# A change to a kernel

A Trainium2 kernel in raw Bass. Each change is traced through the code before it is run; then its result is given, and at the end why.

## The inputs

The reference program's inputs, by name, type and shape:

~~~text
x: float32 [32, 64, 512]
ctx_4096: float32 [32, 64, 512]
fside_Bx32xSxS2_0: float32 [32, 32, 64, 64]
mask_BxSxS2_bk0: bool [32, 64, 64]
g_xattn: float32 [1]
g_ffn: float32 [1]
L0_xattn_Wq: float32 [512, 4096]
L0_xattn_Wk: float32 [512, 4096]
L0_xattn_Wv: float32 [512, 4096]
L0_xattn_Wo: float32 [4096, 512]
L0_ffn_c1_w: float32 [16, 512]
L0_ffn_c2_w: float32 [1792, 16]
L0_ffn_w1: float32 [1792, 512]
L0_ffn_w2t: float32 [1792, 512]
~~~

## The kernel

This version passes the check below. Parts that the changes do not touch are left out, as marked.

~~~python
from contextlib import ExitStack
import numpy as np
import concourse.bass as bass
from concourse import mybir
F32 = mybir.dt.float32
F32R = mybir.dt.float32r
BF16 = mybir.dt.bfloat16
U8 = mybir.dt.uint8
ALU = mybir.AluOpType
ACT = mybir.ActivationFunctionType
AX = mybir.AxisListType
B, S, D, H, DH = 32, 64, 512, 32, 128
INTER, SPARSITY, RANK = 1792, 32, 16
P = 128
PAIRS = B * S // P
HALVES = 2
PPH = PAIRS // HALVES
HTOK = PPH * P
HPG = 2
GROUPS = H // HPG
GC = HPG * DH
ITERS = HALVES * GROUPS
CH = D // P
TB = 512
NTB = HTOK // TB
OUTS = 12
HUS = 2 * OUTS // PPH
PIECE = 1024
RAW = 3
XR = 3
SCALE = float(np.float32(1.0) / np.sqrt(np.float32(DH)))
EPS = 1e-5
MASKED = -1e37
IC = INTER // P
NBLK = INTER // SPARSITY
IB = [(0, 512), (512, 512), (1024, 512), (1536, 256)]
TGRP = [(0, 4), (4, 4), (8, 4), (12, 2)]
X2R = 5
FU = 256
SLOTS = ITERS * PPH
FIRST_SLOT = -PPH
POOL_CONSTS = 4 + SPARSITY
def pieces():
    start = [("wk", 0, PIECE)] + [("ctx", c, PIECE) for c in range(CH)] + [("wv", 0, PIECE)]
    out = [(*q, FIRST_SLOT - 1, "act", "dve") for q in start]
    for s in range(FIRST_SLOT, SLOTS):
        it, i = divmod(s, PPH)
        for at, kind, nxt in ((1, "wq", 1), (4, "wo", 1), (3, "wk", 2), (6, "wv", 2)):
            if i == at and it + nxt < ITERS:
                out.append((kind, it + nxt, PIECE, s, "dve", "pool"))
        if s in (xn_base(1) - 2, xn_base(1) - 1):
            c = CH + 2 * (s - xn_base(1) + 2)
            out += [("ctx", c, PIECE, s, "dve", "dve"), ("ctx", c + 1, PIECE, s, "dve", "dve")]
        if it == ITERS - 1 and i == 0:
            out += [("c1", 0, CH * P, s, "dve", "pool"), ("c2", 0, PIECE, s, "dve", "dve"),
                    ("c2", 1, INTER - PIECE, s, "dve", "dve")]
        if it == ITERS - 1 and 1 <= i < 5:
            out += [("w1", n, PIECE, s, "dve", "dve" if n % 2 else "pool")
                    for n in range(2 * i - 2, min(2 * i, 7))]
    out += [("w2", n, PIECE, SLOTS + 3, "dve", "pool") for n in range(7)]
    return out
def ffn_uses():
    turn = [0, 0]
    def two(base, i, use):
        turn[i] += 1
        return (use, base + (turn[i] - 1) % 2)
    out = [two(0, 0, ("x", 0)), two(0, 0, ("x", 1)), two(0, 0, ("t", 0))]
    out += [two(0, 0, ("sel", 0, k)) for k in range(4)]
    out += [two(0, 0, ("h", 0, k)) for k in range(4)]
    for j in range(PAIRS):
        for k in range(4):
            if j == 0:
                out.append((("sel", 1, k), 2 + k % 2))
            if j and k == 0:
                out.append((("out", j - 1), 6))
            out.append(two(4, 1, ("ht", j, k)))
            if j % 2 == 0 and j + 3 < PAIRS and k == 1:
                out += [two(4, 1, ("x", j + 2)), two(4, 1, ("x", j + 3))]
        if j % 2 == 0 and j + 3 < PAIRS:
            out.append((("t", j // 2 + 1), 7))
        for k in range(4):
            if j + 1 < PAIRS:
                out.append((("h", j + 1, k), k % 2))
            if j + 2 < PAIRS:
                out.append((("sel", j + 2, k), 2 + k % 2))
    out.append((("out", PAIRS - 1), 6))
    return out
def xn_base(half):
    return PPH * (GROUPS * half - 1)
def x_tiles():
    out = []
    for s in range(FIRST_SLOT - 1, SLOTS + 3):
        for half in range(HALVES):
            j = s - xn_base(half)
            if 0 <= j < 4:
                out += [("ln", PPH * half + 2 * j, s), ("ln", PPH * half + 2 * j + 1, s)]
            p = s - 3 - PPH * (GROUPS * (half + 1) - 1)
            if 0 <= p < PPH:
                out.append(("res", PPH * half + p, s))
    return out
def psw_uses():
    out = []
    for s in range(FIRST_SLOT, SLOTS + 2):
        if 0 <= s - 2 < SLOTS:
            out.append(("wo", s - 2))
        for half in range(HALVES):
            j = s - xn_base(half)
            if 0 <= j < 4:
                out += [("xn", PPH * half + 2 * j), ("xn", PPH * half + 2 * j + 1)]
    return out
def build(nc, x, ctx_t, bias, mask, gates, wq, wk, wv, wo, c1, c2, w1, w2, out):
    PIECES = pieces()
    piece_no = {(q[0], q[1]): n for n, q in enumerate(PIECES)}
    F_USES = ffn_uses()
# ... lines 115 to 120 left out
    XT = x_tiles()
    xt_no = {(k, t): n for n, (k, t, _) in enumerate(XT)}
    PSW = psw_uses()
    psw_no = {u: n for n, u in enumerate(PSW)}
    n_psw = len(PSW)
    LN_TILES = PAIRS
    x1_dram = nc.dram_tensor("x1_between_halves", [PAIRS, P, D], F32, kind="Internal").ap()
    with ExitStack() as whole:
        def sb(stack, name, shape, dt):
            return stack.enter_context(nc.sbuf_tensor(name, shape, dt))
        def sem(name):
            return whole.enter_context(nc.semaphore(name))
        bank = [whole.enter_context(nc.psum_tensor(f"bank{i}", [P, 512], F32)) for i in range(8)]
        ident = sb(whole, "ident", [P, P], F32)
        raw = [sb(whole, f"raw{i}", [P, PIECE], F32) for i in range(RAW)]
# ... lines 136 to 144 left out
        with ExitStack() as st:
            xnt = [sb(st, f"xnt_{n}", [P, CH, HTOK], F32R) for n in ("hi", "lo")]
            ctxt = [sb(st, f"ctxt_{n}", [P, CH, HTOK], F32R) for n in ("hi", "lo")]
            wkvq = {k: [sb(st, f"{k}_{n}", [P, CH, GC], F32R) for n in ("hi", "lo")]
                    for k in ("wk", "wv", "wq")}
            kt, v, bias_in = [None] * 2, [None] * 2, [None] * 2
            for i in range(2):
                kt[i] = sb(st, f"kt{i}", [P, HPG, HTOK], F32)
                v[i] = sb(st, f"v{i}", [P, PPH, GC], F32)
                bias_in[i] = sb(st, f"bias_in{i}", [P, PPH, HPG * S], F32)
            qt = sb(st, "qt", [P, HPG, HTOK], F32)
            acc = sb(st, "attn_sum", [P, PPH, D], F32)
            wo_s = [[sb(st, f"wo{i}_{n}", [P, HPG, D], F32R) for n in ("hi", "lo")] for i in range(2)]
            cxo = [[sb(st, f"attn_t{i}_{n}", [P, HPG, P], F32R) for n in ("hi", "lo")] for i in range(2)]
            mask_in = sb(st, "mask_in", [P, PAIRS, S], U8)
            mask_add = sb(st, "mask_add", [P, PAIRS, S], BF16)
            valid = sb(st, "row_has_key", [P, PAIRS], F32)
            bm = [sb(st, f"bias_mask{i}", [P, HPG, S], F32) for i in range(2)]
            sc = [sb(st, f"scores{i}", [P, HPG, S], F32) for i in range(2)]
            ex = [sb(st, f"exp{i}", [P, HPG, S], F32) for i in range(2)]
            negmax = [sb(st, f"negmax{i}", [P, HPG], F32) for i in range(2)]
            rsum = [sb(st, f"rowsum{i}", [P, HPG], F32) for i in range(2)]
            rinv = [sb(st, f"rowinv{i}", [P, HPG], F32) for i in range(2)]
            pb = [sb(st, f"probs_blockdiag{i}", [P, HPG, P], F32) for i in range(2)]
            pt = [sb(st, f"probs_t{i}", [P, HPG, P], F32) for i in range(2)]
            xt = [sb(st, f"x_tile{i}", [P, D], F32) for i in range(XR)]
        with ExitStack() as st:
            w1s = [sb(st, f"w1_{n}", [P, CH * INTER], F32R) for n in ("hi", "lo")]
            c1s = [sb(st, f"c1_{n}", [P, CH, P], F32R) for n in ("hi", "lo")]
            c2s = sb(st, "c2_stacked", [P, INTER], F32R)
            xft, ts, x2 = [None] * 2, [None] * 2, [None] * X2R
            def per_unit(i):
                xft[i] = [sb(st, f"xft{i}_{n}", [P, CH, FU], F32R) for n in ("hi", "lo")]
                ts[i] = sb(st, f"low_rank_stacked{i}", [P, FU], F32R)
                x2[2 * i:2 * i + 2] = [sb(st, f"x1_tile{n}", [P, D], F32) for n in (2 * i, 2 * i + 1)]
# ... lines 180 to 190 left out
        raw_in = [sem(f"dma_raw{i}") for i in range(RAW)]
# ... lines 192 to 196 left out
        x1_out = [sem(f"dma_x1_store{i}") for i in range(PPH)]
        out_sem = [sem(f"dma_out{i}") for i in range(X2R)]
        pe_proj = sem("pe_proj")
        pe_score = sem("pe_score")
# ... lines 201 to 211 left out
        act_hi = sem("act_hi")
# ... lines 213 to 244 left out
        block = whole.enter_context(nc.Block())
        def wait(eng, s, n):
            if n > 0:
                eng.wait_ge(s, n)
        def ring(eng, sems, n):
            eng.wait_ge(sems[n % len(sems)], 16 * (n // len(sems) + 1))
        def dest(kind, i):
            if kind == "ctx":
                return ctxt[0][:, i % CH, :], ctxt[1][:, i % CH, :]
            if kind in wkvq:
                return [t[:, :, :].rearrange("p a b -> p (a b)") for t in wkvq[kind]]
            if kind == "wo":
                return [t[:, :, :].rearrange("p a b -> p (a b)") for t in wo_s[i % 2]]
            if kind == "w1":
                return [t[:, i * PIECE:(i + 1) * PIECE] for t in w1s]
            if kind == "w2":
                return w2s[:, i, 0, :], w2s[:, i, 1, :]
            if kind == "c1":
                return [t[:, :, :].rearrange("p a b -> p (a b)") for t in c1s]
            a = i * PIECE
            b = min(a + PIECE, INTER)
            return c2s[:, a:b], c2s[:, a:b]
        def source(kind, i):
            if kind == "ctx":
                return ctx_t[i // CH, i % CH]
            if kind in ("wk", "wv", "wq", "wo"):
                return {"wk": wk, "wv": wv, "wq": wq, "wo": wo}[kind][i % GROUPS]
            if kind == "c1":
                return c1
            t = {"w1": w1, "w2": w2, "c2": c2}[kind]
            return t[:, i * PIECE:min((i + 1) * PIECE, t.shape[1])]
        def wait_dest_free(eng, kind, i):
            if kind == "ctx" and i >= CH:
                wait(eng, pe_proj, OUTS * (GROUPS - 1) + 8)
            if kind in wkvq:
                wait(eng, pe_proj, OUTS * (i - 1) + {"wk": 4, "wv": 8, "wq": 12}[kind])
            if kind == "wo" and i >= 2:
                wait(eng, pe_psw, psw_no[("wo", PPH * (i - 1) - 1)] + 1)
            if kind == "c1":
                wait_early_free(eng)
            if kind == "w2" and i == 0:
                wait_late_free(eng)
        hi_sem = {"dve": dve_hi, "act": act_hi}
        lo_sem = {"dve": dve_lo, "pool": pool_lo}
        def pieces_to(n, column):
            return sum(q[column] == PIECES[n][column] for q in PIECES[:n + 1])
        def wait_hi(eng, n):
            wait(eng, hi_sem[PIECES[n][4]], pieces_to(n, 4))
        def wait_split(eng, n):
            wait(eng, lo_sem[PIECES[n][5]], pieces_to(n, 5))
        def wait_bank_free(eng, use):
            b = f_before[use]
            if b is None:
                bk = f_bank[use]
                wait(eng, (act_proj, act_proj, dve_s, dve_s, act_pt, dve_clo, dve_psw, dve_psw)[bk],
                     (OUTS * ITERS, OUTS * ITERS, SLOTS, SLOTS, SLOTS, SLOTS, n_psw, n_psw)[bk])
            elif b[0] in ("x", "t", "out"):
                wait(eng, {"x": dve_fx, "t": dve_t, "out": dve_o}[b[0]], b[1] + 1)
            else:
                wait(eng, {"sel": act_i, "h": dve_hm, "ht": dve_hl}[b[0]], 4 * b[1] + b[2] + 1)
        def wait_early_free(eng):
            wait(eng, pe_proj, OUTS * ITERS)
            wait(eng, pe_score, PPH * (ITERS - 1))
            wait(eng, pe_pv, PPH * (ITERS - 1))
            wait(eng, pool_bm, PPH * (ITERS - 1))
        def wait_late_free(eng):
            wait(eng, pe_psw, n_psw)
            wait(eng, dve_acc, PAIRS)
            for q in x1_out:
                eng.wait_ge(q, 16 * HALVES)
        @block.sync
        def _(sp):
            todo = []
            def add(slot, order, f):
                todo.append((slot, order, len(todo), f))
            def load_piece(n):
                kind, i, cols = PIECES[n][:3]
                if n >= RAW:
                    wait_split(sp, n - RAW)
                sp.dma_start(raw[n % RAW][:, 0:cols], source(kind, i)).then_inc(raw_in[n % RAW], 16)
            def load_x(n):
                kind, t, _ = XT[n]
                if n >= XR:
                    k0, t0, _ = XT[n - XR]
                    if k0 == "ln":
                        wait(sp, dve_xn, t0 + 1)
                    else:
                        wait(sp, dve_acc, t0 + 1)
                sp.dma_start(xt[n % XR][:, :], x[t]).then_inc(xt_in[n % XR], 16)
            def load_bias(it):
                wait(sp, pool_bm, PPH * (it - 1))
                sp.dma_start(bias_in[it % 2][:, :, :], bias[it]).then_inc(bias_sem[it % 2], 16)
            def store_x1(t):
                wait(sp, dve_acc, t + 1)
                sp.dma_start(x1_dram[t], acc[:, t % PPH, :]).then_inc(x1_out[t % PPH], 16)
            def load_x2(t):
                if t >= X2R:
                    sp.wait_ge(out_sem[t % X2R], 16 * (t // X2R))
                elif t < 2:
                    wait_early_free(sp)
                elif t == 2:
                    wait_late_free(sp)
                sp.wait_ge(x1_out[t % PPH], 16 * (t // PPH + 1))
                sp.dma_start(x2[t % X2R][:, :], x1_dram[t]).then_inc(x2_in[t % X2R], 16)
            for t in range(2):
                add(PPH * (ITERS - 1), -1, lambda t=t: load_x2(t))
            for t in range(2, X2R):
                add(SLOTS + 3, -1, lambda t=t: load_x2(t))
            add(-97, 0, lambda: sp.dma_start(mask_in[:, :, :], mask).then_inc(mask_sem, 16))
            for n in range(len(PIECES)):
                add(PIECES[n - RAW][3] if n >= RAW else -99, 0, lambda n=n: load_piece(n))
            for n in range(len(XT)):
                add(XT[n - XR][2] if n >= XR else -98, 1, lambda n=n: load_x(n))
            for it in range(ITERS):
# ... lines 359 to 363 left out
            for item in todo[:2 * RAW]:
                item[3]()
            sp.dma_start(gate_in[:, :], gates).then_inc(gate_sem, 16)
            for item in todo[2 * RAW:]:
                item[3]()
            for t in range(PAIRS):
                wait(sp, dve_o, t + 1)
                sp.dma_start(out[t], x2[t % X2R][:, :]).then_inc(out_sem[t % X2R], 16)
                if t + X2R < PAIRS:
                    load_x2(t + X2R)
            for k in range(X2R):
                sp.wait_ge(out_sem[k], 16 * len(range(k, PAIRS, X2R)))
            for k in range(PPH):
                sp.wait_ge(x1_out[k], 16 * HALVES)
        @block.gpsimd
        def _(pool):
            pool.memset(ident[:, :], 0.0).then_inc(pool_own, 1)
            for i in range(2):
                pool.memset(pb[i][:, :, :], 0.0).then_inc(pool_c, 1)
            pool.memset(minus_half[:, :], -0.5).then_inc(pool_c, 1)
            for t in range(SPARSITY):
                pool.memset(rank_w[:, t:t + 1], float(SPARSITY - t)).then_inc(pool_c, 1)
            wait(pool, pool_own, 1)
            pool.affine_select(out=ident[:, :], in_=ident[:, :], compare_op=ALU.not_equal, fill=1.0,
                               base=0, pattern=[[-1, P]], channel_multiplier=1).then_inc(pool_c, 1)
            own = [1]
            def do_rstd(n):
                wait(pool, dve_stat, n + 1)
                wait(pool, dve_xn, n - 1)
                pool.tensor_scalar(veps[n % 2][:, :], mv[n % 2][:, 1:2], EPS, None, ALU.add)\
                    .then_inc(pool_own, 1)
                own[0] += 1
                wait(pool, pool_own, own[0])
                pool.tensor_tensor(rstd[n % 2][:, :], veps[n % 2][:, :], minus_half[:, :], ALU.pow)\
                    .then_inc(pool_rstd, 1)
            def do_bm(s):
                it, p = divmod(s, PPH)
                if s == 0:
                    wait(pool, dve_mask, 2)
                if p == 0:
                    ring(pool, bias_sem, it)
                wait(pool, dve_s, s - 1)
                tile = PPH * (it // GROUPS) + p
                pool.tensor_tensor(
                    bm[s % 2][:, :, :], bias_in[it % 2][:, p, :].rearrange("p (h k) -> p h k", h=HPG),
                    mask_add[:, tile, :].unsqueeze(1).broadcast_to([P, HPG, S]), ALU.add)\
                    .then_inc(pool_bm, 1)
            def do_lo(n):
                kind, i, cols = PIECES[n][:3]
                hi, lo = dest(kind, i)
                wait_hi(pool, n)
                pool.tensor_tensor(lo, raw[n % RAW][:, 0:cols], hi.bitcast(F32), ALU.subtract)\
                    .then_inc(pool_lo, 1)
            def rank(t):
                wait(pool, dve_e, t + 1)
                pool.tensor_tensor(is_max[:, :, :], is_max[:, :, :],
                                   rank_w[:, :].unsqueeze(1).broadcast_to([P, NBLK, SPARSITY]), ALU.mult)\
                    .then_inc(pool_e, 1)
            n = 0
            for s in range(FIRST_SLOT - 1, SLOTS + 4):
# ... lines 424 to 427 left out
                    do_rstd(LN_TILES)
                    do_rstd(LN_TILES + 1)
                if 0 <= s + 1 < SLOTS:
                    do_bm(s + 1)
                if s == SLOTS - 3:
                    rank(0)
                if s == SLOTS + 3:
                    do_rstd(LN_TILES + 2)
                    do_rstd(LN_TILES + 3)
                while n < len(PIECES) and PIECES[n][3] == s:
                    if PIECES[n][5] == "pool":
                        do_lo(n)
                    n += 1
                    if s == SLOTS + 3 and n == len(PIECES) - 4:
                        rank(1)
            for j in range(PAIRS):
                if j % 2 and j + 4 < PAIRS:
                    do_rstd(LN_TILES + j + 3)
                    do_rstd(LN_TILES + j + 4)
                if j + 2 < PAIRS:
                    rank(j + 2)
        @block.scalar
        def _(act):
            for n, (kind, i, cols, _, by, _) in enumerate(PIECES):
                if by == "act":
                    ring(act, raw_in, n)
                    act.activation(dest(kind, i)[0], raw[n % RAW][:, 0:cols], ACT.Copy).then_inc(act_hi, 1)
            act.wait_ge(gate_sem, 16)
            act.activation(gate[:, :], gate_in[:, :], ACT.Tanh).then_inc(act_gate, 1)
            def evac(n):
                it, k = divmod(n, OUTS)
                wait(act, pe_proj, n + 1)
                b = bank[n % 2][:, :]
                if k < 4:
                    tb, h = divmod(k, HPG)
                    wait(act, pe_score, PPH * (it - 1))
                    o = kt[it % 2][:, h, tb * TB:(tb + 1) * TB]
                elif k < 8:
                    j = k - 4
                    wait(act, pe_pv, PPH * (it - 1))
                    o = v[it % 2][:, 2 * j:2 * j + 2, :].rearrange("p a b -> p (a b)")
                else:
                    tb, h = divmod(k - 8, HPG)
                    wait(act, pe_score, PPH * (it - 1) + (tb + 1) * (TB // P))
                    o = qt[:, h, tb * TB:(tb + 1) * TB]
                act.activation(o, b, ACT.Copy).then_inc(act_proj, 1)
            def exps(s):
                wait(act, dve_max, s + 1)
                wait(act, dve_p, s - 1)
                for h in range(HPG):
                    last = act.activation(ex[s % 2][:, h, :], sc[s % 2][:, h, :], ACT.Exp,
                                          bias=negmax[s % 2][:, h:h + 1], scale=1.0,
                                          accum_out=rsum[s % 2][:, h:h + 1])
                last.then_inc(act_exp, 1)
            def probs_t(s):
                wait(act, pe_pt, s + 1)
                wait(act, pe_pv, s - 1)
                act.activation(pt[s % 2][:, :, :].rearrange("p a b -> p (a b)"), bank[4][:, 0:HPG * P],
                               ACT.Copy).then_inc(act_pt, 1)
            def chi(s):
                wait(act, pe_pv, s + 1)
                if s >= 2:
                    wait(act, pe_psw, psw_no[("wo", s - 2)] + 1)
                act.activation(cxo[s % 2][0][:, :, :].rearrange("p a b -> p (a b)"),
                               bank[5][:, 0:HPG * P], ACT.Copy).then_inc(act_chi, 1)
            def xhi(t):
                n = psw_no[("xn", t)]
                wait(act, pe_psw, n + 1)
                if t >= PPH:
                    wait(act, pe_proj, OUTS * GROUPS)
                p = t % PPH
                act.activation(xnt[0][:, :, p * P:(p + 1) * P],
                               bank[6 + n % 2][:, :].rearrange("p (c t) -> p c t", c=CH),
                               ACT.Copy).then_inc(act_xhi, 1)
            def fx_hi(t):
                wait(act, pe_x, t + 1)
                wait(act, pe_h, 4 * (2 * (t // 2) - 2))
                u, a = divmod(t, 2)
                act.activation(xft[u % 2][0][:, :, a * P:(a + 1) * P],
                               bank[f_bank[("x", t)]][:, :].rearrange("p (c t) -> p c t", c=CH),
                               ACT.Copy).then_inc(act_fx, 1)
            def sel(t, k):
                wait(act, dve_e, t)
                a, w = IB[k]
                wait(act, pe_i, 4 * t + k + 1)
                act.activation(pick[:, a:a + w], bank[f_bank[("sel", t, k)]][:, 0:w], ACT.Copy)\
                    .then_inc(act_i, 1)
            def ht_hi(t, k):
                a, w = TGRP[k]
                wait(act, pe_ht, 4 * t + k + 1)
                if t:
                    wait(act, pe_ou, 4 * (t - 1) + k + 1)
                act.activation(hmt[0][:, a:a + w, :].rearrange("p a b -> p (a b)"),
                               bank[f_bank[("ht", t, k)]][:, 0:w * P], ACT.Copy).then_inc(act_h, 1)
            for s in range(FIRST_SLOT, SLOTS + 2):
                it, i = divmod(s, PPH)
# ... lines 524 to 548 left out
                    chi(s - 1)
                if done[2] is not None:
                    evac(done[2])
                if s == SLOTS - PPH + 3:
                    sel(0, 2)
                    sel(0, 3)
            wait_late_free(act)
            for j in range(PAIRS):
                for k in range(4):
                    if j == 0:
                        sel(1, k)
                    ht_hi(j, k)
                    if j % 2 == 0 and j + 3 < PAIRS and k == 1:
                        fx_hi(j + 2)
                        fx_hi(j + 3)
                for k in range(4):
                    if j + 2 < PAIRS:
                        sel(j + 2, k)
        @block.vector
        def _(dve):
            step = [0]
            def link(ins):
                step[0] += 1
                ins.then_inc(dve_step, 1)
                return step[0]
            def after(n):
                dve.wait_ge(dve_step, n)
            def masks():
                dve.wait_ge(mask_sem, 16)
                dve.tensor_scalar(mask_add[:, :, :], mask_in[:, :, :], -MASKED, MASKED, ALU.mult, ALU.add)\
                    .then_inc(dve_mask, 1)
                dve.tensor_reduce(valid[:, :], mask_in[:, :, :], AX.X, ALU.max).then_inc(dve_mask, 1)
            def split(n):
                kind, i, cols, _, by_hi, by_lo = PIECES[n]
                hi, lo = dest(kind, i)
                r = raw[n % RAW][:, 0:cols]
                if by_hi == "dve":
                    wait_dest_free(dve, kind, i)
                    ring(dve, raw_in, n)
                    dve.tensor_copy(hi, r).then_inc(dve_hi, 1)
                if by_lo == "dve":
                    wait_hi(dve, n)
                    if kind != "c2":
                        dve.tensor_tensor(lo, r, hi.bitcast(F32), ALU.subtract).then_inc(dve_lo, 1)
                        return
                    for q in (32, 96):
                        rows = slice(q, q + 32)
                        last = dve.tensor_tensor(lo[rows], r[rows], hi[rows].bitcast(F32), ALU.subtract)
                    last.then_inc(dve_lo, 1)
            def ln_stats(n, src):
                wait(dve, dve_xn, n - 1)
                wait(dve, pool_rstd, n - 1)
                a = link(dve.bn_stats(stats[n % 2][:, :], src))
                after(a)
                dve.bn_aggr(mv[n % 2][:, :], stats[n % 2][:, :]).then_inc(dve_stat, 1)
            def ln_norm(n, src, transposed, k):
                wait(dve, pool_rstd, n + 1)
                wait(dve, transposed, k)
                dve.tensor_scalar(xn[n % 2][:, :], src, mv[n % 2][:, 0:1], rstd[n % 2][:, :],
                                  ALU.subtract, ALU.mult).then_inc(dve_xn, 1)
            def scores(s):
                wait(dve, pe_score, s + 1)
                wait(dve, pool_bm, s + 1)
                wait(dve, act_exp, s - 1)
                dve.scalar_tensor_tensor(out=sc[s % 2][:, :, :],
                                         in0=bank[2 + s % 2][:, 0:HPG * S].rearrange("p (h k) -> p h k", h=HPG),
                                         scalar=SCALE, in1=bm[s % 2][:, :, :],
                                         op0=ALU.mult, op1=ALU.add).then_inc(dve_s, 1)
                wait(dve, dve_s, s + 1)
                dve.tensor_reduce(negmax[s % 2][:, :], sc[s % 2][:, :, :], AX.X, ALU.max, negate=True)\
                    .then_inc(dve_max, 1)
# ... lines 620 to 633 left out
            def clo(s):
                wait(dve, act_chi, s + 1)
                hi, lo = (t[:, :, :].rearrange("p a b -> p (a b)") for t in cxo[s % 2])
                dve.tensor_tensor(lo, bank[5][:, 0:HPG * P], hi.bitcast(F32), ALU.subtract)\
                    .then_inc(dve_clo, 1)
# ... lines 639 to 657 left out
            def xlo(t):
                n = psw_no[("xn", t)]
                p = t % PPH
                wait(dve, act_xhi, t + 1)
                dve.tensor_tensor(xnt[1][:, :, p * P:(p + 1) * P],
                                  bank[6 + n % 2][:, :].rearrange("p (c t) -> p c t", c=CH),
                                  xnt[0][:, :, p * P:(p + 1) * P].bitcast(F32), ALU.subtract)\
                    .then_inc(dve_psw, 1)
            L = LN_TILES
            def f_ln(ts_):
                for t in ts_:
                    ring(dve, x2_in, t)
                    ln_stats(L + t, x2[t % X2R][:, :])
                for t in ts_:
                    if t >= 2:
                        ln_norm(L + t, x2[t % X2R][:, :], pe_x, t - 1)
                    else:
                        ln_norm(L + t, x2[t % X2R][:, :], pe_psw, psw_no[("xn", PAIRS - 2 + t)] + 1)
            def fx_lo(t):
                u, a = divmod(t, 2)
                wait(dve, act_fx, t + 1)
                dve.tensor_tensor(xft[u % 2][1][:, :, a * P:(a + 1) * P],
                                  bank[f_bank[("x", t)]][:, :].rearrange("p (c t) -> p c t", c=CH),
                                  xft[u % 2][0][:, :, a * P:(a + 1) * P].bitcast(F32), ALU.subtract)\
                    .then_inc(dve_fx, 1)
            def low_rank(u):
                wait(dve, pe_t, u + 1)
                wait(dve, pe_i, 4 * 2 * (u - 1))
                b = bank[f_bank[("t", u)]]
                a = link(dve.tensor_copy(ts[u % 2][:, :], b[:, 0:FU]))
                after(a)
                dve.tensor_tensor(ts[u % 2][64:128, :], b[64:128, 0:FU],
                                  ts[u % 2][64:128, :].bitcast(F32), ALU.subtract).then_inc(dve_t, 1)
            blk = pick[:, :].rearrange("p (n k) -> p n k", k=SPARSITY)
            mx_done = [0]
            def block_max(t, k):
                a, w = IB[k]
                wait(dve, act_i, 4 * t + k + 1)
                mx_done[0] = link(dve.tensor_reduce(
                    m1[:, a // SPARSITY:(a + w) // SPARSITY],
                    blk[:, a // SPARSITY:(a + w) // SPARSITY, :], AX.X, ALU.max))
            def mark_max(t):
                after(mx_done[0])
                wait(dve, dve_oh, t)
                dve.tensor_tensor(is_max[:, :, :], blk, m1[:, :].unsqueeze(2).broadcast_to([P, NBLK, SPARSITY]),
                                  ALU.is_equal).then_inc(dve_e, 1)
            def block_rank(t):
                wait(dve, pool_e, t + 1)
                mx_done[0] = link(dve.tensor_reduce(m2[:, :], is_max[:, :, :], AX.X, ALU.max))
            def first_max(t):
                after(mx_done[0])
                wait(dve, dve_hm, 4 * (t - 1))
                dve.tensor_tensor(first[t % 2][:, :, :], is_max[:, :, :],
                                  m2[:, :].unsqueeze(2).broadcast_to([P, NBLK, SPARSITY]),
                                  ALU.is_equal).then_inc(dve_oh, 1)
            def pick_h(t, k):
                a, w = IB[k]
                wait(dve, pe_h, 4 * t + k + 1)
                wait(dve, dve_oh, t + 1)
                wait(dve, pe_ht, 4 * (t - 1) + 4)
                dve.scalar_tensor_tensor(
                    out=hm[:, a:a + w], in0=bank[f_bank[("h", t, k)]][:, 0:w], scalar=0.0,
                    in1=first[t % 2][:, :, :].rearrange("p a b -> p (a b)")[:, a:a + w],
                    op0=ALU.max, op1=ALU.mult).then_inc(dve_hm, 1)
            def ht_lo(t, k):
                a, w = TGRP[k]
                wait(dve, act_h, 4 * t + k + 1)
                hi, lo = (x[:, a:a + w, :].rearrange("p a b -> p (a b)") for x in hmt)
                dve.tensor_tensor(lo, bank[f_bank[("ht", t, k)]][:, 0:w * P], hi.bitcast(F32), ALU.subtract)\
                    .then_inc(dve_hl, 1)
            def finish(t):
                wait(dve, pe_ou, 4 * t + 4)
                dve.scalar_tensor_tensor(out=x2[t % X2R][:, :], in0=bank[6][:, :], scalar=gate[:, 1:2],
                                         in1=x2[t % X2R][:, :], op0=ALU.mult, op1=ALU.add)\
                    .then_inc(dve_o, 1)
            n = 0
            for s in range(FIRST_SLOT - 1, SLOTS + 4):
# ... lines 735 to 770 left out
                if s == FIRST_SLOT + 4:
                    masks()
                if 0 <= s - 1 < SLOTS:
                    clo(s - 1)
                if early == 0:
                    f_ln((0, 1))
                if early == 4:
                    for k in range(4):
                        block_max(0, k)
                    mark_max(0)
                if early == 5:
                    block_rank(0)
                    first_max(0)
            f_ln((2, 3))
            for j in range(PAIRS):
                nxt = j + 1 < PAIRS
                prep = j % 2 == 0 and j + 3 < PAIRS
                if j == 0:
                    for k in range(4):
                        block_max(1, k)
                        ht_lo(0, k)
                        if k == 1:
                            fx_lo(2)
                            fx_lo(3)
                        if k == 3:
                            mark_max(1)
                    low_rank(1)
                    while n < len(PIECES):
                        split(n)
                        n += 1
                    block_rank(1)
                    first_max(1)
                else:
                    ht_lo(j, 0)
                    if nxt:
                        block_rank(j + 1)
                    ht_lo(j, 1)
                    if nxt:
                        first_max(j + 1)
                    if prep:
                        fx_lo(j + 2)
                        fx_lo(j + 3)
                    ht_lo(j, 2)
                    if prep:
                        low_rank(j // 2 + 1)
                    ht_lo(j, 3)
                    finish(j - 1)
                for k in range(4):
                    if nxt:
                        pick_h(j + 1, k)
                    if j + 2 < PAIRS:
                        block_max(j + 2, k)
                    if k == 2 and j % 2 and j + 4 < PAIRS:
                        f_ln((j + 3, j + 4))
                if j + 2 < PAIRS:
                    mark_max(j + 2)
            finish(PAIRS - 1)
        @block.tensor
        def _(pe):
            def three(o, a, b, first_mm, last_mm):
                pe.matmul(o, a[0], b[0], start=first_mm, stop=False)
                pe.matmul(o, a[0], b[1], start=False, stop=False)
                return pe.matmul(o, a[1], b[0], start=False, stop=last_mm)
            def hi_lo(ts_, *idx):
                return [t[idx] for t in ts_]
# ... lines 836 to 864 left out
            def scores(s):
                it, p = divmod(s, PPH)
                if p == 0:
                    wait(pe, act_proj, OUTS * (it + 1))
                wait(pe, dve_s, s - 1)
                for q in range(2):
                    cols = slice(p * P + q * S, p * P + (q + 1) * S)
                    for h in range(HPG):
                        mm = pe.matmul(bank[2 + s % 2][q * S:(q + 1) * S, h * S:(h + 1) * S],
                                       qt[:, h, cols], kt[it % 2][:, h, cols], start=True, stop=True)
                mm.then_inc(pe_score, 1)
            def probs_t(s):
                wait(pe, dve_p, s + 1)
                wait(pe, act_pt, s)
                for h in range(HPG):
                    mm = pe.transpose(bank[4][:, h * P:(h + 1) * P], pb[s % 2][:, h, :], ident[:, :])
                mm.then_inc(pe_pt, 1)
            def attend(s):
                it, p = divmod(s, PPH)
                wait(pe, act_pt, s + 1)
                wait(pe, dve_clo, s)
                for h in range(HPG):
                    mm = pe.matmul(bank[5][:, h * P:(h + 1) * P], v[it % 2][:, p, h * DH:(h + 1) * DH],
                                   pt[s % 2][:, h, :], start=True, stop=True)
                mm.then_inc(pe_pv, 1)
            def project_out(s):
                it = s // PPH
                n = psw_no[("wo", s)]
                wait(pe, dve_psw, n - 1)
                if s % PPH == 0:
                    wait_split(pe, piece_no[("wo", it)])
                wait(pe, dve_clo, s + 1)
                for h in range(HPG):
                    mm = three(bank[6 + n % 2][:, :], hi_lo(cxo[s % 2], full, h, full),
                               hi_lo(wo_s[it % 2], full, h, full), h == 0, h == HPG - 1)
                mm.then_inc(pe_psw, 1)
            def transpose_x(t):
                n = psw_no[("xn", t)]
                wait(pe, dve_psw, n - 1)
                wait(pe, dve_xn, t + 1)
                for c in range(CH):
                    mm = pe.transpose(bank[6 + n % 2][:, c * P:(c + 1) * P], xn[t % 2][:, c * P:(c + 1) * P],
                                      ident[:, :])
                mm.then_inc(pe_psw, 1)
            def f_transpose_x(t):
                wait_bank_free(pe, ("x", t))
                wait(pe, dve_xn, LN_TILES + t + 1)
                for c in range(CH):
                    mm = pe.transpose(bank[f_bank[("x", t)]][:, c * P:(c + 1) * P],
                                      xn[t % 2][:, c * P:(c + 1) * P], ident[:, :])
                mm.then_inc(pe_x, 1)
            def low_rank(u):
                wait_bank_free(pe, ("t", u))
                wait(pe, dve_fx, 2 * u + 2)
                if u == 0:
                    wait_split(pe, piece_no[("c1", 0)])
                for c in range(CH):
                    mm = three(bank[f_bank[("t", u)]][:, 0:FU], hi_lo(c1s, full, c, full),
                               hi_lo(xft[u % 2], full, c, full), c == 0, c == CH - 1)
                mm.then_inc(pe_t, 1)
            def selector(t, k):
                u, a = divmod(t, 2)
                wait_bank_free(pe, ("sel", t, k))
                wait(pe, dve_t, u + 1)
                if t == 0 and k == 0:
                    wait_split(pe, piece_no[("c2", 1)])
                c0, w = IB[k]
                pe.matmul(bank[f_bank[("sel", t, k)]][:, 0:w], ts[u % 2][:, a * P:(a + 1) * P],
                          c2s[:, c0:c0 + w], start=True, stop=True).then_inc(pe_i, 1)
            def hidden(t, k, cs):
                u, a = divmod(t, 2)
                c0, w = IB[k]
                if cs[0] == 0:
                    wait_bank_free(pe, ("h", t, k))
                    wait(pe, dve_fx, t + 1)
                    if t == 0:
                        for n in range(c0 * CH // PIECE, (c0 + w) * CH // PIECE):
                            wait_split(pe, piece_no[("w1", n)])
                for c in cs:
                    col = c0 * CH + c * w
# ... lines 945 to 949 left out
            def transpose_h(t, k):
                a, w = TGRP[k]
                wait_bank_free(pe, ("ht", t, k))
                wait(pe, dve_hm, 4 * t + k + 1)
                for c in range(a, a + w):
                    mm = pe.transpose(bank[f_bank[("ht", t, k)]][:, (c - a) * P:(c - a + 1) * P],
                                      hm[:, c * P:(c + 1) * P], ident[:, :])
                mm.then_inc(pe_ht, 1)
            def output(t, k):
                a, w = TGRP[k]
                if k == 0:
                    wait_bank_free(pe, ("out", t))
                wait(pe, dve_hl, 4 * t + k + 1)
                if t == 0:
                    for n in range(a // 2, (a + w + 1) // 2):
                        wait_split(pe, piece_no[("w2", n)])
                for c in range(a, a + w):
                    o = (c % 2) * D
                    wh, wl = (w2s[:, c // 2, q, o:o + D] for q in range(2))
                    mm = three(bank[6][:, :], hi_lo(hmt, full, c, full), (wh, wl), c == 0, c == IC - 1)
                mm.then_inc(pe_ou, 1)
            def filler(i, u):
                if i == 1 and u:
                    f_transpose_x(u - 1)
                if i == 2 and u == 1:
                    low_rank(0)
                if i == 3 and u:
                    selector(0, 2 * u - 2)
                    selector(0, 2 * u - 1)
                if i >= 4:
                    hidden(0, i - 4, ((0,), (1, 2), (3,))[u])
# ... lines 981 to 1001 left out
                    j = s - xn_base(half)
                    if 0 <= j < 4:
                        transpose_x(PPH * half + 2 * j)
                        transpose_x(PPH * half + 2 * j + 1)
            for j in range(PAIRS):
                prep = j % 2 == 0 and j + 3 < PAIRS
                for k in range(4):
                    if j == 0:
                        selector(1, k)
                    if j:
                        output(j - 1, k)
                    transpose_h(j, k)
                    if prep and k == 1:
                        f_transpose_x(j + 2)
                        f_transpose_x(j + 3)
                if prep:
                    low_rank(j // 2 + 1)
                for k in range(4):
                    if j + 1 < PAIRS:
# ... lines 1021 to 1025 left out
_ORDER = ["x", "ctx_t", "bias", "mask", "gates", "wq", "wk", "wv", "wo", "c1", "c2", "w1", "w2"]
def layouts(a):
    def cols(w):
        return w.reshape(CH, P, GROUPS, GC).transpose(2, 1, 0, 3).reshape(GROUPS, P, CH * GC)
    gates = np.concatenate([np.broadcast_to(a["g_xattn"].reshape(1, 1), (P, 1)),
# ... lines 1031 to 1034 left out
    c1 = np.zeros((D, 4, 32), np.float32)
    c1[:, :, :RANK] = a["L0_ffn_c1_w"].T[:, None, :]
    c2 = np.zeros((4, 32, INTER), np.float32)
    c2[:, :RANK, :] = a["L0_ffn_c2_w"].T[None]
    w1 = a["L0_ffn_w1"].T.reshape(CH, P, INTER).transpose(1, 0, 2)
# ... lines 1040 to 1054 left out
def kernel(**inputs):
# ... lines 1056 to 1060 left out
    for name in _ORDER:
        a = np.ascontiguousarray(laid[name])
        arrays[f"in_{name}"] = a
        args.append(nc.dram_tensor(f"in_{name}", a.shape, mybir.dt.from_np(a.dtype), kind="ExternalInput").ap())
    out = nc.dram_tensor("out_0", [PAIRS, P, D], F32, kind="ExternalOutput").ap()
# ... lines 1066 to 1069 left out
~~~

## The check

Each version is built for the chip and then run in the instruction-level simulator with its race detector on. The run must end, and the outputs must be finite and agree with the reference within bounds. A version can fail by a data race, a semaphore race, a deadlock, NaN or inf, wrong values, a read of memory that it has not written, or a refusal by the build. The simulator fills memory that was never written with NaN and refuses most reads of bytes that still belong to an earlier tile.

## Change 1, to the kernel above

~~~diff
--- before.py
+++ after.py
@@ -52,12 +52,12 @@
             c = CH + 2 * (s - xn_base(1) + 2)
             out += [("ctx", c, PIECE, s, "dve", "dve"), ("ctx", c + 1, PIECE, s, "dve", "dve")]
         if it == ITERS - 1 and i == 0:
-            out += [("c1", 0, CH * P, s, "dve", "pool"), ("c2", 0, PIECE, s, "dve", "dve"),
-                    ("c2", 1, INTER - PIECE, s, "dve", "dve")]
+            out += [("c1", 0, CH * P, s, "act", "pool"), ("c2", 0, PIECE, s, "act", "dve"),
+                    ("c2", 1, INTER - PIECE, s, "act", "dve")]
         if it == ITERS - 1 and 1 <= i < 5:
-            out += [("w1", n, PIECE, s, "dve", "dve" if n % 2 else "pool")
+            out += [("w1", n, PIECE, s, "act", "dve" if n % 2 else "pool")
                     for n in range(2 * i - 2, min(2 * i, 7))]
-    out += [("w2", n, PIECE, SLOTS + 3, "dve", "pool") for n in range(7)]
+    out += [("w2", n, PIECE, SLOTS + 3, "act", "pool" if n % 2 else "dve") for n in range(7)]
     return out
 def ffn_uses():
     turn = [0, 0]
@@ -68,13 +68,15 @@
     out += [two(0, 0, ("sel", 0, k)) for k in range(4)]
     out += [two(0, 0, ("h", 0, k)) for k in range(4)]
     for j in range(PAIRS):
+        if j == 0:
+            out += [two(4, 1, ("x", 2)), two(4, 1, ("x", 3))]
         for k in range(4):
             if j == 0:
                 out.append((("sel", 1, k), 2 + k % 2))
             if j and k == 0:
                 out.append((("out", j - 1), 6))
             out.append(two(4, 1, ("ht", j, k)))
-            if j % 2 == 0 and j + 3 < PAIRS and k == 1:
+            if j and j % 2 == 0 and j + 3 < PAIRS and k == 1:
                 out += [two(4, 1, ("x", j + 2)), two(4, 1, ("x", j + 3))]
         if j % 2 == 0 and j + 3 < PAIRS:
             out.append((("t", j // 2 + 1), 7))
@@ -148,12 +150,16 @@
             wkvq = {k: [sb(st, f"{k}_{n}", [P, CH, GC], F32R) for n in ("hi", "lo")]
                     for k in ("wk", "wv", "wq")}
             kt, v, bias_in = [None] * 2, [None] * 2, [None] * 2
-            for i in range(2):
+            def per_iteration(i):
                 kt[i] = sb(st, f"kt{i}", [P, HPG, HTOK], F32)
+                if i:
+                    qt[0] = sb(st, "qt", [P, HPG, HTOK], F32)
                 v[i] = sb(st, f"v{i}", [P, PPH, GC], F32)
                 bias_in[i] = sb(st, f"bias_in{i}", [P, PPH, HPG * S], F32)
-            qt = sb(st, "qt", [P, HPG, HTOK], F32)
-            acc = sb(st, "attn_sum", [P, PPH, D], F32)
+            qt = [None]
+            per_iteration(0)
+            per_iteration(1)
+            qt = qt[0]
             wo_s = [[sb(st, f"wo{i}_{n}", [P, HPG, D], F32R) for n in ("hi", "lo")] for i in range(2)]
             cxo = [[sb(st, f"attn_t{i}_{n}", [P, HPG, P], F32R) for n in ("hi", "lo")] for i in range(2)]
             mask_in = sb(st, "mask_in", [P, PAIRS, S], U8)
@@ -168,6 +174,7 @@
             pb = [sb(st, f"probs_blockdiag{i}", [P, HPG, P], F32) for i in range(2)]
             pt = [sb(st, f"probs_t{i}", [P, HPG, P], F32) for i in range(2)]
             xt = [sb(st, f"x_tile{i}", [P, D], F32) for i in range(XR)]
+            acc = sb(st, "attn_sum", [P, PPH, D], F32)
         with ExitStack() as st:
             w1s = [sb(st, f"w1_{n}", [P, CH * INTER], F32R) for n in ("hi", "lo")]
             c1s = [sb(st, f"c1_{n}", [P, CH, P], F32R) for n in ("hi", "lo")]
@@ -284,6 +291,9 @@
                 wait_early_free(eng)
             if kind == "w2" and i == 0:
                 wait_late_free(eng)
+            if kind == "w2" and i == 4:
+                for q in x1_out:
+                    eng.wait_ge(q, 16 * HALVES)
         hi_sem = {"dve": dve_hi, "act": act_hi}
         lo_sem = {"dve": dve_lo, "pool": pool_lo}
         def pieces_to(n, column):
@@ -307,11 +317,11 @@
             wait(eng, pe_score, PPH * (ITERS - 1))
             wait(eng, pe_pv, PPH * (ITERS - 1))
             wait(eng, pool_bm, PPH * (ITERS - 1))
+        def wait_k_q_free(eng):
+            wait(eng, pe_score, SLOTS)
         def wait_late_free(eng):
             wait(eng, pe_psw, n_psw)
             wait(eng, dve_acc, PAIRS)
-            for q in x1_out:
-                eng.wait_ge(q, 16 * HALVES)
         @block.sync
         def _(sp):
             todo = []
@@ -343,13 +353,13 @@
                 elif t < 2:
                     wait_early_free(sp)
                 elif t == 2:
-                    wait_late_free(sp)
+                    wait_k_q_free(sp)
                 sp.wait_ge(x1_out[t % PPH], 16 * (t // PPH + 1))
                 sp.dma_start(x2[t % X2R][:, :], x1_dram[t]).then_inc(x2_in[t % X2R], 16)
             for t in range(2):
                 add(PPH * (ITERS - 1), -1, lambda t=t: load_x2(t))
             for t in range(2, X2R):
-                add(SLOTS + 3, -1, lambda t=t: load_x2(t))
+                add(SLOTS, -1, lambda t=t: load_x2(t))
             add(-97, 0, lambda: sp.dma_start(mask_in[:, :, :], mask).then_inc(mask_sem, 16))
             for n in range(len(PIECES)):
                 add(PIECES[n - RAW][3] if n >= RAW else -99, 0, lambda n=n: load_piece(n))
@@ -431,15 +441,15 @@
                     do_bm(s + 1)
                 if s == SLOTS - 3:
                     rank(0)
-                if s == SLOTS + 3:
+                if s == SLOTS + 1:
                     do_rstd(LN_TILES + 2)
                     do_rstd(LN_TILES + 3)
+                if s == SLOTS + 3:
+                    rank(1)
                 while n < len(PIECES) and PIECES[n][3] == s:
                     if PIECES[n][5] == "pool":
                         do_lo(n)
                     n += 1
-                    if s == SLOTS + 3 and n == len(PIECES) - 4:
-                        rank(1)
             for j in range(PAIRS):
                 if j % 2 and j + 4 < PAIRS:
                     do_rstd(LN_TILES + j + 3)
@@ -448,10 +458,17 @@
                     rank(j + 2)
         @block.scalar
         def _(act):
-            for n, (kind, i, cols, _, by, _) in enumerate(PIECES):
-                if by == "act":
-                    ring(act, raw_in, n)
-                    act.activation(dest(kind, i)[0], raw[n % RAW][:, 0:cols], ACT.Copy).then_inc(act_hi, 1)
+            n = [0]
+            def his(s):
+                while n[0] < len(PIECES) and PIECES[n[0]][3] == s:
+                    kind, i, cols, _, by, _ = PIECES[n[0]]
+                    if by == "act":
+                        wait_dest_free(act, kind, i)
+                        ring(act, raw_in, n[0])
+                        act.activation(dest(kind, i)[0], raw[n[0] % RAW][:, 0:cols], ACT.Copy)\
+                            .then_inc(act_hi, 1)
+                    n[0] += 1
+            his(FIRST_SLOT - 1)
             act.wait_ge(gate_sem, 16)
             act.activation(gate[:, :], gate_in[:, :], ACT.Tanh).then_inc(act_gate, 1)
             def evac(n):
@@ -552,15 +569,21 @@
                 if s == SLOTS - PPH + 3:
                     sel(0, 2)
                     sel(0, 3)
+                his(s)
+            wait_k_q_free(act)
+            fx_hi(2)
+            fx_hi(3)
             wait_late_free(act)
             for j in range(PAIRS):
                 for k in range(4):
                     if j == 0:
                         sel(1, k)
                     ht_hi(j, k)
-                    if j % 2 == 0 and j + 3 < PAIRS and k == 1:
+                    if j and j % 2 == 0 and j + 3 < PAIRS and k == 1:
                         fx_hi(j + 2)
                         fx_hi(j + 3)
+                if j == 0:
+                    his(SLOTS + 3)
                 for k in range(4):
                     if j + 2 < PAIRS:
                         sel(j + 2, k)
@@ -774,6 +797,8 @@
                     clo(s - 1)
                 if early == 0:
                     f_ln((0, 1))
+                if s == SLOTS + 1:
+                    f_ln((2, 3))
                 if early == 4:
                     for k in range(4):
                         block_max(0, k)
@@ -781,7 +806,8 @@
                 if early == 5:
                     block_rank(0)
                     first_max(0)
-            f_ln((2, 3))
+            fx_lo(2)
+            fx_lo(3)
             for j in range(PAIRS):
                 nxt = j + 1 < PAIRS
                 prep = j % 2 == 0 and j + 3 < PAIRS
@@ -789,37 +815,37 @@
                     for k in range(4):
                         block_max(1, k)
                         ht_lo(0, k)
-                        if k == 1:
-                            fx_lo(2)
-                            fx_lo(3)
                         if k == 3:
                             mark_max(1)
                     low_rank(1)
-                    while n < len(PIECES):
+                    while n < len(PIECES) - 3:
                         split(n)
                         n += 1
                     block_rank(1)
                     first_max(1)
                 else:
                     ht_lo(j, 0)
-                    if nxt:
-                        block_rank(j + 1)
                     ht_lo(j, 1)
-                    if nxt:
-                        first_max(j + 1)
                     if prep:
                         fx_lo(j + 2)
                         fx_lo(j + 3)
+                    if nxt:
+                        block_rank(j + 1)
                     ht_lo(j, 2)
+                    if nxt:
+                        first_max(j + 1)
+                    ht_lo(j, 3)
                     if prep:
                         low_rank(j // 2 + 1)
-                    ht_lo(j, 3)
                     finish(j - 1)
                 for k in range(4):
                     if nxt:
                         pick_h(j + 1, k)
                     if j + 2 < PAIRS:
                         block_max(j + 2, k)
+                    if j == 0 and k:
+                        split(n)
+                        n += 1
                     if k == 2 and j % 2 and j + 4 < PAIRS:
                         f_ln((j + 3, j + 4))
                 if j + 2 < PAIRS:
@@ -1005,13 +1031,16 @@
                         transpose_x(PPH * half + 2 * j + 1)
             for j in range(PAIRS):
                 prep = j % 2 == 0 and j + 3 < PAIRS
+                if j == 0:
+                    f_transpose_x(2)
+                    f_transpose_x(3)
                 for k in range(4):
                     if j == 0:
                         selector(1, k)
                     if j:
                         output(j - 1, k)
                     transpose_h(j, k)
-                    if prep and k == 1:
+                    if j and prep and k == 1:
                         f_transpose_x(j + 2)
                         f_transpose_x(j + 3)
                 if prep:
~~~

### Trace

1. The hunks, in order.
- `pieces`: the hi copies of c1, c2, w1 and w2 go to `act`; the w2 lo splits go to dve for even n and pool for odd n.
- `ffn_uses`: ("x",2) and ("x",3) take banks before ht(0,*).
- Layout: `qt` moves between kt1 and v1, and `acc` goes last.
- `wait_dest_free`: w2 piece 4 waits x1_out; `wait_late_free` loses that wait.
- New `wait_k_q_free` (pe_score 256) gates x2 loads 2..4, now queued at slot 256.
- pool: `do_rstd` 18 and 19 at slot 257; `rank(1)` before the w2 splits.
- act: `his(s)`, early `fx_hi(2)`/`fx_hi(3)`, and `his(SLOTS + 3)` after j=0's ht_hi.
- dve: f_ln((2,3)) at slot 257, early fx_lo, the last three splits inside the pick loop, and a reordered else branch.
- tensor: f_transpose_x(2) and (3) go before j=0.

2. Layout. PAIRS=16, PPH=8, HTOK=1024, ITERS=32, SLOTS=256. In bytes from the overlay base: xnt and ctxt 0–65536, wkvq to 90112, kt0 to 98304, v0 to 106496, bias_in0 to 110592, kt1 to 118784, qt to 126976, v1 to 135168, bias_in1 to 139264, wo_s to 155648. The small tiles and xt end near 176240, and acc ends near 192624. No tile changes size, so the total is unchanged.

3. Does the second overlay fit the weaker waits? w1s, c1s and c2s fill 0–68608. A unit is 8192+1024+4096 = 13312 bytes. The calls that place per_unit(1), x2[4], hmt and w2s are left out. kt1 and qt now form 16384 adjacent bytes; a unit plus x2[4] needs 15360. That agrees with the gate `wait(eng, pe_score, SLOTS)`, since PE's scores are the last readers of kt and qt. The placement itself is not printed.

4. Who protects acc, read by the x1 store DMAs? The new line is `if kind == "w2" and i == 4`, waiting 32 on each x1_out. A w2 piece takes 8192 bytes; if w2s ends the overlay, acc's 16384 bytes meet only its last pieces, which suits i == 4. act writes pieces 5 and 6 later on the same engine, and lo writers go through `wait_hi`. hmt is written after `wait_late_free` without x1_out, so it must lie below acc; its allocation is left out.

5. act_hi counts. `his` walks PIECES in slot order; calls cover -9, -8..257 and 259, and pieces exist only there. act_hi rises in piece order, so `pieces_to(n, 4)` matches. The raw ring still holds: sp waits on the lo split, which waits on hi, which reads raw first.

6. Early-free waits formerly made by dve at c1 are now made by act in `his(248)`. dve's later writes into that region follow `wait_hi` for c2, and act_hi at that count implies c1 and the early wait. pool's c1 lo does likewise. act's wait needs pe_pv 248, which `chi(247)` in slot 248 already required. pe_proj 384 is needed by evac and by scores(248). No cycle there.

7. Can dve's or pool's slot-248 lo wait on act while act waits on them? pool issues do_bm(249) before do_lo, so scores through 249 are fed. On dve the place of `split` within the slot is left out; if it preceded scores(248) while act's exps(248) preceded `his`, the two would block. The printed lines do not settle that. Consumers have room: low_rank(0) in slot 250 for c1, selectors in 251 for c2, hidden(0,0) in 252 for w1 pieces 0 and 1 from slot 249, and hidden(0,3) in 255 for piece 6 from 252.

8. Banks. ("x",2) takes 4 and ("x",3) takes 5; both have no earlier FFN use, so PE waits act_pt 256 and dve_clo 256. clo follows act_chi, so bank 5's other reader is finished too. ht(0,0) takes 4 and now waits dve_fx 3; ht(0,1) takes 5 and waits dve_fx 4. dve issues fx_lo(2) and (3) before its j loop, and PE's order matches F_USES. The two inserted uses leave parity unchanged.

9. The f_ln((2,3)) chain. sp's x2 loads wait pe_score 256 and x1_out 16. They are queued at slot 256; the res x loads were queued by slot 255, so scores(255) needs nothing behind them. PE's transposes then wait dve_xn 19 and 20. act's fx_hi waits pe_x 3 and 4. Acyclic.

10. xft[1]'s old occupants. pe_score 256 implies dve_s 254 (`wait(pe, dve_s, s - 1)`), hence pool_bm 254, so bias_in0's last read at 247 is covered as well as kt1 and qt. act itself waited on pe_pv through its probs and chi work.

11. Tail of j=0. act does sel(1,*) and ht_hi(0,*), then w2 hi 0..6. Loads of pieces 3, 4, 5 and 6 need splits 0 (dve), 1 (pool), 2 (dve) and 3 (pool). dve's loop to len-3 covers 0..3, so act finishes without splits 4..6. pool's rank(1) needs mark_max(1), which dve issues before any w2 split; block_rank(1) then sees pool_e 2.

12. dve's in-loop splits 4, 5 and 6 come at k=1, 2, 3 after pick_h(1,k) and block_max(2,k). Those need hidden(1,k), selector(2,k) and sel(2,k), none of which needs splits 4..6. PE's output(0,2), the first user of piece 4, is in j=1. Could x1 stores sit behind w2 loads on sp? Load 6 waits only split 3, before act's x1_out wait on piece 4, so the stores are still reached. The index is safe if dve's left-out slot loop does not consume slot 259; the old trailing `while` indicates that.

13. Else branch: fx_lo(j+2) still precedes ht_lo(j,2), as bank reuse requires. block_rank still follows rank(j+1) on pool, and first_max still precedes pick_h(j+1). low_rank after ht_lo(j,3) matches PE, whose low_rank follows all four transposes. Links `mx_done` remain paired.

14. Legality: act already copied fp32 raw into F32R tiles. The Trainium skill allows ScalarE to read and write SBUF, and GpSimd receives no PSUM operand.

15. Weighing. No printed line yields a fault. The riskiest new access is act's write of w2 piece 4 over acc while a store may read it; `eng.wait_ge(q, 16 * HALVES)` closes it given the inferred placement. The remaining doubt is dve's split position and the unseen allocations. The forecast is a pass.

Verdict before the run: it passes the check (chance of passing: 77 in 100).

### Result

The version passed the check.

## Why change 1 passed

A near version deadlocked:

~~~text
DeadlockException: Deadlock detected!
simulate(): machine quiescent with 14 timeline(s) still parked — deadlock:
  Core 0: ACT waits for SP, SP waits for DVE, DVE waits for ACT.
  Core 0: ACT is stuck at I-5460 (Activation, kernel.py:468): dma_raw2 (Sem102) is 784 and must be >= 800. SP I-524 (DMACopy, kernel.py:334) would add 16, but SP is stuck at it; 1 more instruction would add to it.
  Core 0: SP is stuck at I-524 (DMACopy, kernel.py:334): dve_lo (Sem140) is 15 and must be >= 16. DVE I-10711 (TensorTensor, kernel.py:615) would add 1, but come
~~~

From that version to this one:

~~~diff
--- before.py
+++ after.py
@@ -445,10 +445,10 @@
                     do_rstd(LN_TILES + 2)
                     do_rstd(LN_TILES + 3)
+                if s == SLOTS + 3:
+                    rank(1)
                 while n < len(PIECES) and PIECES[n][3] == s:
                     if PIECES[n][5] == "pool":
                         do_lo(n)
                     n += 1
-                    if s == SLOTS + 3 and n == len(PIECES) - 4:
-                        rank(1)
             for j in range(PAIRS):
                 if j % 2 and j + 4 < PAIRS:
@@ -580,9 +580,9 @@
                         sel(1, k)
                     ht_hi(j, k)
-                    if j == 0 and k == 1:
-                        his(SLOTS + 3)
                     if j and j % 2 == 0 and j + 3 < PAIRS and k == 1:
                         fx_hi(j + 2)
                         fx_hi(j + 3)
+                if j == 0:
+                    his(SLOTS + 3)
                 for k in range(4):
                     if j + 2 < PAIRS:
@@ -819,5 +819,5 @@
                             mark_max(1)
                     low_rank(1)
-                    while n < len(PIECES):
+                    while n < len(PIECES) - 3:
                         split(n)
                         n += 1
@@ -844,4 +844,7 @@
                     if j + 2 < PAIRS:
                         block_max(j + 2, k)
+                    if j == 0 and k:
+                        split(n)
+                        n += 1
                     if k == 2 and j % 2 and j + 4 < PAIRS:
                         f_ln((j + 3, j + 4))
~~~

The riskiest placement is `his(SLOTS + 3)` on ACT. PIECES holds 153 entries and w2 is 146..152. Piece 149 (w2 3) needs `raw[2]` back from piece 146, so SP waits `wait_split(sp, n - RAW)`. That split is DVE's lo of w2 0, the 16th dve_lo (6 start, 4 ctx, 2 c2, 3 w1, then w2 0).

The near version called `his` after `ht_hi(0, 1)`. Its message fits exactly: ACT wants dma_raw2 at 800 = 16·(149//3 + 1), and SP wants dve_lo at 16. DVE reaches that split only after all of j=0's `block_max(1, k)` and `ht_lo(0, k)`. Those for k=2 and 3 need `sel(1, k)` and `ht_hi(0, k)`, which ACT issues after `his`. Likely DVE is parked at `block_max(1, 2)`, wanting act_i 7; the text is cut before that.

Here `his` follows all four `ht_hi`, so DVE arrives at its splits 0 and 2; with Pool's splits 1 and 3, these are all that loads 3..6 require. The rule comes from the code, with the Trainium skill's statement that ScalarE's queue is strict FIFO. The moved `rank(1)` and the `len(PIECES) - 3` spread are not needed by this cycle (not run separately).

On a chip. No chip run of this version is shown, and a pass in the simulator leaves that open.

The trace in hindsight. Step 11 decides it: ACT does `sel(1,*)` and `ht_hi(0,*)` before w2 hi 0..6, and loads 3..6 need only splits 0..3; recounted, this holds. It does not say that the order after `ht_hi` is what breaks the cycle, and step 15 ranks acc above it. Steps 3 and 4 (w2s, hmt and per_unit(1) placement), 7 (DVE's split position) and 12 (slot 259 not consumed) rest on left-out lines. The pass settles them for this simulator run.

To carry over. When a strict-FIFO engine takes over a batch of ring-buffered copies, count which later loads need a buffer freed by another engine. Check that everything that engine needs first is issued ahead of the batch.
